# A change to a kernel

A Trainium2 kernel in raw Bass. Each change is traced through the code before it is run; then its result is given, and at the end why.

## The inputs

From the reference program:

~~~python
kernel_name = 'mk_vit_tower_d1_tok_img1024_r4_765c38'
~~~

The reference program's inputs, by name, type and shape:

~~~text
x: float32 [16, 3, 96, 96]
L0_tok_W: float32 [256, 768]
L0_tok_b: float32 [256]
L0_tok_class_token: float32 [1, 1, 256]
L0_tok_pos_embedding: float32 [1, 37, 256]
L0_attn_Wq: float32 [256, 1024]
L0_attn_bq: float32 [1024]
L0_attn_Wk: float32 [256, 1024]
L0_attn_bk: float32 [1024]
L0_attn_Wv: float32 [256, 1024]
L0_attn_bv: float32 [1024]
L0_attn_Wo: float32 [1024, 256]
L0_attn_bo: float32 [256]
L0_ffn_router_w: float32 [256, 8]
L0_ffn_router_b: float32 [8]
L0_ffn_w1: float32 [8, 256, 1024]
L0_ffn_b1: float32 [8, 1024]
L0_ffn_w2: float32 [8, 1024, 256]
L0_ffn_b2: float32 [8, 256]
~~~

## The kernel

This version passes the check below. Parts that the changes do not touch are left out, as marked.

~~~python
from contextlib import ExitStack
import concourse.bass as bass
from concourse import mybir
IMAGES, CHANNELS, SIDE, PATCH = 16, 3, 96, 16
GRID = SIDE // PATCH
SEQ = GRID * GRID + 1
TOKENS = IMAGES * SEQ
D = 256
DC = D // 128
PATCH_IN = CHANNELS * PATCH * PATCH
PC = PATCH_IN // 128
HEADS, HD = 16, 64
PAIRS = HEADS * HD // 128
EXPERTS, HIDDEN = 8, 1024
HC = HIDDEN // 128
CAP = -(-TOKENS * 5 // (EXPERTS * 4))
SLOTS = EXPERTS * CAP
HALF_SLOTS = SLOTS // 2
EMB_ROWS = SEQ + 2
LOW_ROWS = 64
ALL_ROWS = 112
TILES = [(s, min(128, TOKENS - s)) for s in range(0, TOKENS, 128)]
NT = len(TILES)
PER = 3
AT = [(s, min(PER * SEQ, TOKENS - s)) for s in range(0, TOKENS, PER * SEQ)]
W3 = PER * SEQ
HALF = TOKENS // 2
EPS = 1e-5
BIG = 2.0 ** 126
WARM_UP = 10
SPLIT = 2
RB_ROWS = 65
C_ID, C_EPS, C_TRI, C_ONE, C_SLOT, C_EXP, C_ML, C_MR, C_TOK, C_SPARE, C_END = 0, 128, 136, 264, 392, 488, 496, 608, 720, 730, 736
ROWS = 96
PARTS = 2 * EXPERTS + 2
def build(nc, patches, wT, emb, consts, wq, wk, wv, bqk, bv, wo, bo, rw, rb, w1, b1, w2, b2, out):
    f32, f32r, bf16, u32 = mybir.dt.float32, mybir.dt.float32r, mybir.dt.bfloat16, mybir.dt.uint32
    ALU, ACT, AX = mybir.AluOpType, mybir.ActivationFunctionType, mybir.AxisListType
    ctx = ExitStack()
    with ctx:
        def sem(name):
            return ctx.enter_context(nc.semaphore(name))
        arena = ctx.enter_context(nc.sbuf_tensor("arena", [128, 212736 // 4], f32))
        base = nc.sbuf_base - 212736
        at = [base]
        def region(n_bytes):
            start = at[0]
            at[0] += -(-n_bytes // 32) * 32
            assert at[0] <= base + 212736
            return start
        def sb(name, shape, dt, offset=None):
            n_bytes = 2 if dt == bf16 else 4
            for n in shape[1:]:
                n_bytes *= n
            return nc.alloc_sbuf_tensor_at(name, shape, dt, offset=region(n_bytes) if offset is None else offset)
        EXPERT_BYTES = 4 * (DC * HIDDEN + HC * D)
# ... lines 57 to 95 left out
        w1_sb = [sb(f"w1_{e}", [128, DC, HIDDEN], f32, slot_at[e]) for e in range(EXPERTS)]
# ... lines 97 to 121 left out
        b1_sb = sb("b1_sb", [128, EXPERTS, HC], f32)
# ... lines 123 to 132 left out
        first = sb("first", [128, NT, EXPERTS], f32)
# ... lines 134 to 152 left out
        bank = [ctx.enter_context(nc.psum_tensor(f"bank{i}", [128, 512], f32)) for i in range(8)]
# ... lines 154 to 160 left out
        def sems(names):
            return [sem(n) for n in names.split()]
# ... lines 163 to 173 left out
        V_ORDER = [(0, 0), (1, 0), (0, 1), (1, 1)] + [(t, half) for t in range(2, NT) for half in range(2)]
        (patch_mm, ln_T, v_mm, qk_mm, scores_mm, e_T, pv_mm, wo_mm, router_mm, count_mm, dispatch_mm, gate_mm,
         gate_T, up_mm, down_mm) = sems(
            "patch_mm ln_T v_mm qk_mm scores_mm e_T pv_mm wo_mm router_mm count_mm dispatch_mm gate_mm "
            "gate_T up_mm down_mm")
        warm_mm = sem("warm_mm")
        rb_zero, rb_high_ready, rb_low_ready, rb_ready = sems("rb_zero rb_high_ready rb_low_ready rb_ready")
        (h_ready, std_ready, lnT_hi_ready, lnT_ready, qk0_ready, exp_ready, oT_ready, gate_exp_ready,
         xe0_ready, gate_rows_ready, gelu_table, gelu_ready) = sems(
            "h_ready std_ready lnT_hi_ready lnT_ready qk0_ready exp_ready oT_ready gate_exp_ready "
            "xe0_ready gate_rows_ready gelu_table gelu_ready")
        (zeros_ready, wo_hi_ready, oT_lo_ready, bf_ready, stats_ready, mv_ready, rstd_ready, ln_ready, lnT_lo_ready, w_hi_ready, v_ready, qk1_ready,
         max_ready, inv_ready, eT_ready, h2_ready, top_ready, top_at_ready, first_ready, chosen_ready, logits_ready,
         slot_ready, p_ready, shifted_ready, gate_sum_ready, gate_inv_ready, gates_ready, gate_hi_ready,
         gate_lo_ready, xe1_ready, slot_gate_hi_ready, slot_gate_ready, hidden_hi_ready, hidden_ready) = sems(
            "zeros_ready wo_hi_ready oT_lo_ready bf_ready stats_ready mv_ready rstd_ready ln_ready lnT_lo_ready w_hi_ready v_ready qk1_ready "
            "max_ready inv_ready eT_ready h2_ready top_ready top_at_ready first_ready chosen_ready logits_ready "
            "slot_ready p_ready shifted_ready gate_sum_ready gate_inv_ready gates_ready gate_hi_ready "
            "gate_lo_ready xe1_ready slot_gate_hi_ready slot_gate_ready hidden_hi_ready hidden_ready")
        (token_no_ready, token_low_ready, token_ready, spare_ready, row_found_ready, row_at_ready, y_gated, y_blank, row_blank_ready, b2_gated) = sems(
            "token_no_ready token_low_ready token_ready spare_ready row_found_ready row_at_ready y_gated y_blank row_blank_ready b2_gated")
        zero_ready, w_lo_ready, hb_ready, norm_ready, x_hi_ready, x_lo_ready, upto_ready, w2_hi_ready, w2_lo0_ready, w2_lo1_ready, wo_lo_ready = sems(
            "zero_ready w_lo_ready hb_ready norm_ready x_hi_ready x_lo_ready upto_ready w2_hi_ready w2_lo0_ready w2_lo1_ready wo_lo_ready")
        V_BANKS, QK_BANKS, LATE_QK_BANK = [0, 1, 2], [3, 4, 7], 7
        EMBED_BANKS = range(NT)
        E_BANKS = [4, 5]
        WO_BANKS = [7, 7, 0, 7, 3]
        LNT2_BANKS = [1, 5, 1, 5, 5]
        ROUTER_BANKS = [4, 2, 4, 3, 4]
        LOGIT_COLS, COUNT_COLS = slice(0, EXPERTS), slice(EXPERTS, 2 * EXPERTS)
        XE_BANKS = [[0, 1], [2, 7]]
        GATE_BANKS = [3, 2]
        UP_BANKS, HIDDEN_BANKS, DOWN_BANKS = [4, 7], [0, 1], [5, 6]
        def lnT_bank(i):
            return bank[5 + i % 2 if i < NT else LNT2_BANKS[i - NT]]
        def out_bank(g):
            return bank[7 if g == 6 else 6]
        def score_bank(g, b):
            return bank[2 * (g % 2) + b]
        GROUPS = [(0, len(AT) - 1)] + [(0, a) for a in range(len(AT) - 1)] + [(1, a) for a in range(len(AT))]
        NG = len(GROUPS)
        QK_UNITS = [(pair, which, half) for pair in range(PAIRS // 2) for which in range(2) for half in range(2)]
        QK_UNITS += [(pair, which, half) for half in range(2) for pair in range(PAIRS // 2, PAIRS) for which in range(2)]
        EARLY = len(QK_UNITS) // 2 + 1
        LATE_PLACES = [(0, 1), (0, 2), (0, 1), (0, 1), (0, 1), (0, 1), (0, 1), (0,)]
        FIRST_LATE = len(QK_UNITS) * 3 // 4 - EARLY
        LATE_AT = {}
        for s, places in enumerate(LATE_PLACES):
            for k in places:
                LATE_AT[s, k] = EARLY + len(LATE_AT)
        assert EARLY + len(LATE_AT) == len(QK_UNITS)
        WO_STEP = NG - 2
        LOW_LAST = (WO_STEP - 3,)
        SPLIT_STEPS = (WO_STEP - 2, WO_STEP - 1)
        W_PIECES = [(2, c, half) for half in range(2) for c in range(DC)]
        W_PIECES += [(i, c, half) for half in range(2) for i in range(2) for c in range(DC)]
        V_MOVES = []
        for t, (ts, tn) in enumerate(TILES):
            for a, (s, n) in enumerate(AT):
                lo, hi = max(s, ts), min(s + n, ts + tn)
                whole = lo + max(0, hi - lo) // 16 * 16
                V_MOVES += [(t, a, x, y) for x, y in ((lo, whole), (whole, hi)) if x < y]
        V_PIECES = 4
        WO_PIECES = 4
        def late_bank(k):
            return bank[6 if k in (1, 3) else LATE_QK_BANK]
        def late_unit(step, k):
            return LATE_AT.get((step, k))
        block = ctx.enter_context(nc.Block())
        @block.sync
        def _(sp):
            for i in range(2):
                cs = slice(i * PC // 2, (i + 1) * PC // 2)
                for t in range(SPLIT):
                    sp.dma_start(patches_sb[:, t, cs, :], patches[:, t, cs, :]).then_inc(half_in[t][i], 16)
            for t in range(SPLIT, NT):
                sp.dma_start(patches_sb[:, t, :, :], patches[:, t, :, :]).then_inc(patches_in[t], 16)
                if t == SPLIT:
                    sp.dma_start(const_sb[:, 0:C_TRI], consts[:, 0:C_TRI]).then_inc(ident_in, 16)
            sp.dma_start(const_sb[:, C_TRI:C_END], consts[:, C_TRI:C_END]).then_inc(const_in, 16)
            for i, w in ((2, wv), (0, wq), (1, wk)):
                sp.dma_start(w_raw[:, i, :, :], w.rearrange("(c p) n -> p c n", p=128)).then_inc(w_in[i], 16)
                if i == 2:
                    sp.dma_start(bv_sb[:, :], bv.unsqueeze(0).to_broadcast([128, 1024])).then_inc(bv_in, 16)
            sp.dma_start(wo_sb[:, :, :], wo.rearrange("(c p) n -> p c n", p=128)).then_inc(wo_in, 16)
            sp.dma_start(bqk_sb[:, :, :], bqk).then_inc(bqk_in, 16)
            sp.dma_start(bo_sb[:, :], bo.unsqueeze(0).to_broadcast([128, D])).then_inc(bo_in, 16)
            sp.dma_start(rw_sb[:, :, :], rw.rearrange("(c p) n -> p c n", p=128)).then_inc(router_in, 16)
            sp.dma_start(rb_sb[:, :], rb.unsqueeze(0).to_broadcast([128, EXPERTS])).then_inc(router_in, 16)
            sp.dma_start(b1_sb[:, :, :], b1).then_inc(b1_in, 16)
            def load_expert(e):
                sp.dma_start(w1_sb[e][:, :, :], w1[e].rearrange("(c p) n -> p c n", p=128)).then_inc(expert_in[e], 16)
                sp.dma_start(w2_sb[e][:, :, :], w2[e].rearrange("(c p) n -> p c n", p=128)).then_inc(expert_in[e], 16)
            for t, a, first_row, end_row in V_MOVES:
                sp.wait_ge(v_ready, V_ORDER.index((t, 1)) + 1)
                sp.dma_start(v_sb[first_row - AT[a][0]:end_row - AT[a][0], a, :],
                             v_rows[first_row - TILES[t][0]:end_row - TILES[t][0], t, :]).then_inc(v_grouped, 16)
            sp.wait_ge(v_grouped, 16 * len(V_MOVES))
            load_expert(0)
            sp.wait_ge(v_mm, 2 * NT)
            sp.wait_ge(qk_mm, len(QK_UNITS))
            load_expert(1)
            sp.dma_start(b2_sb[:, :, :], b2.unsqueeze(0).to_broadcast([CAP, EXPERTS, D])).then_inc(b2_in, 16)
            sp.wait_ge(pv_mm, NG)
            load_expert(2)
            sp.wait_ge(wo_mm, NT)
            load_expert(3)
            load_expert(4)
            def set_out(t):
                s, n = TILES[t]
                sp.wait_ge(h2_ready, t + 1)
                sp.dma_start(out[s:s + n, :], h_sb[0:n, t, :]).then_inc(out_set, 16)
            for t in range(NT):
                set_out(t)
            for e, used in ((5, 0), (6, 1), (7, 2)):
                sp.wait_ge(down_mm, used + 1)
                load_expert(e)
            sp.wait_ge(out_set, 16 * NT)
            sp.wait_ge(y_added, 16 * EXPERTS)
        @block.gpsimd
        def _(pool):
            pool.memset(logits[:, :, :], 0.0).then_inc(zero_ready, 1)
            pool.memset(top8[:, :, :], 0.0).then_inc(zero_ready, 1)
            pool.memset(first[:, :, :], 0.0).then_inc(zero_ready, 1)
            pool.memset(slot[:, :, :], 0.0).then_inc(zero_ready, 1)
            pool.memset(chosen[:, :, :], 0.0).then_inc(zero_ready, 1)
# ... lines 300 to 327 left out
            def low_x(t):
                n = TILES[t][1]
                pool.wait_ge(x_hi_ready, t + 1)
                pool.tensor_tensor(x_lo[0:n, t, :], ln_sb[0:n, (NT + t) % 3, :], x_hi[0:n, t, :].bitcast(f32),
                                   ALU.subtract).then_inc(x_lo_ready, 1)
            def sum_chosen(t):
                n = TILES[t][1]
                pool.wait_ge(chosen_ready, t + 1)
                if t == 0:
                    pool.tensor_copy(chosen_upto[:, 0, :], chosen[:, 0, :]).then_inc(upto_ready, 1)
                else:
                    pool.wait_ge(upto_ready, t)
                    pool.tensor_tensor(chosen_upto[:, t, :], chosen_upto[:, t - 1, :], chosen[:, t, :],
                                       ALU.add).then_inc(upto_ready, 1)
# ... lines 342 to 350 left out
            def low_w2(e):
                cs = slice(HC // 2, HC)
                pool.wait_ge(w2_hi_ready, 2 * e + 2)
                pool.tensor_tensor(w2_lo[e][:, cs, :], w2_sb[e][:, cs, :], w2_hi[e % 2][:, cs, :].bitcast(f32),
                                   ALU.subtract).then_inc(w2_lo1_ready, 1)
            def add_y(e):
                pool.wait_ge(y_gated, e + 1)
                if e == 0:
                    pool.wait_ge(row_at_ready, 1)
                    pool.wait_ge(out_set, 16 * NT)
                else:
                    pool.wait_ge(y_added, 16 * e)
                pool.indirect_dma_start(out[:, :], bass.IndirectOffsetOnAxis(ap=row_at[:, e:e + 1], axis=0),
                                        y_sb[:, e % 2, :], None, compute_op=ALU.add).then_inc(y_added, 16)
# ... lines 365 to 373 left out
        def _(act):
            for i in range(2):
                cs = slice(i * PC // 2, (i + 1) * PC // 2)
                act.dma_start(wT_sb[:, cs, :], wT[:, cs, :]).then_inc(wT_in[i], 16)
            act.dma_start(emb_sb[:, :], emb).then_inc(emb_in, 16)
            act.wait_ge(zeros_ready, 1)
            act.activation(warm[:, :], zeros_bf[0:1, 0:1], ACT.Sqrt).then_inc(sqrt_table, 1)
            def std_of(i):
                n = TILES[i % NT][1]
                act.wait_ge(mv_ready, i + 1)
                act.activation(std[0:n, i:i + 1], mean_var[0:n, i, 1:2], ACT.Sqrt, bias=eps[0:n, :]).then_inc(std_ready, 1)
            def copy_lnT(i):
                s, n = TILES[i % NT]
                act.wait_ge(ln_T, i + 1)
                src = lnT_bank(i)[:, 0:D].rearrange("p (c n) -> p c n", c=DC)[:, :, 0:n]
                if i < NT:
                    act.activation(lnT_hi[:, :, s:s + n], src, ACT.Copy).then_inc(lnT_hi_ready, 1)
                else:
                    act.activation(lnT_sb[:, :, s:s + n], src, ACT.Copy).then_inc(lnT_ready, 1)
            def weight_high(k):
                i, c, half = W_PIECES[k]
                cols = slice(half * 512, (half + 1) * 512)
                act.wait_ge(w_in[i], 16)
                act.activation(w_hi[:, i, c, cols], w_raw[:, i, c, cols], ACT.Copy).then_inc(w_hi_ready, 1)
# ... lines 398 to 400 left out
            def copy_h(t):
                n = TILES[t][1]
                act.wait_ge(ln_ready, t + 1)
                act.activation(h_sb[0:n, t, :], bank[EMBED_BANKS[t]][0:n, 0:D], ACT.Copy).then_inc(h_ready, 1)
            def high_patches(t):
                act.wait_ge(patches_in[t], 16)
                act.activation(split_hi[:, t - SPLIT, :, :], patches_sb[:, t, :, :], ACT.Copy).then_inc(split_hi_ready, 1)
# ... lines 408 to 443 left out
            for u in range(EARLY):
                pair, which, half = QK_UNITS[u]
                act.wait_ge(qk_mm, u + 1)
                act.activation((qT_sb, kT_sb)[which][:, pair, half * HALF:(half + 1) * HALF],
                               bank[QK_BANKS[u % 3]][:, 0:HALF], ACT.Identity,
                               bias=bqk_sb[:, which, pair:pair + 1]).then_inc(qk0_ready, 1)
            def exps(g, b):
                n = AT[GROUPS[g][1]][1]
                if g >= 2 and b == 0:
                    act.wait_ge(e_T, 2 * (g - 1))
                act.wait_ge(max_ready, 2 * g + b + 1)
                for j in range(4):
                    act.activation(e_sb[0:n, g % 2, b, j, 0:n], score_bank(g, b)[0:n, j * W3:j * W3 + n], ACT.Exp,
                                   bias=neg_max[0:n, g % 2, b, j:j + 1],
                                   accum_out=row_sum[0:n, g % 2, b, j:j + 1]).then_inc(exp_ready, 1)
            def copy_oT(g):
                o, a = GROUPS[g]
                s, n = AT[a]
                act.wait_ge(pv_mm, g + 1)
                act.activation(oT_hi[:, 4 * o:4 * o + 4, s:s + n],
                               out_bank(g)[:, 0:4 * W3].rearrange("p (j n) -> p j n", j=4)[:, :, 0:n],
                               ACT.Copy).then_inc(oT_ready, 1)
# ... lines 466 to 472 left out
            def high_x(t):
                n = TILES[t][1]
                act.wait_ge(ln_ready, NT + t + 1)
                act.activation(x_hi[0:n, t, :], ln_sb[0:n, (NT + t) % 3, :], ACT.Copy).then_inc(x_hi_ready, 1)
            def copy_logits(t):
                n = TILES[t][1]
                act.wait_ge(top_at_ready, t + 1)
                act.activation(logits[0:n, t, :], bank[ROUTER_BANKS[t]][0:n, LOGIT_COLS], ACT.Copy).then_inc(logits_ready, 1)
# ... lines 481 to 499 left out
            def high_w2(e, halves=(0, 1)):
                act.wait_ge(expert_in[e], 32)
                if e == 0:
                    act.wait_ge(wo_mm, NT)
                elif e == 1:
                    act.wait_ge(dispatch_mm, 2 * NT)
                    act.wait_ge(x_lo_ready, NT)
                else:
                    act.wait_ge(down_mm, e - 1)
                for k in halves:
                    cs = slice(k * HC // 2, (k + 1) * HC // 2)
                    act.activation(w2_hi[e % 2][:, cs, :], w2_sb[e][:, cs, :], ACT.Copy).then_inc(w2_hi_ready, 1)
            std_of(NT + 4)
            high_w2(0, (0,))
# ... lines 514 to 518 left out
            act.wait_ge(shifted_ready, 1)
            act.activation(gate_exp[:, :, :], shifted[:, :, :], ACT.Exp).then_inc(gate_exp_ready, 1)
            act.wait_ge(b1_in, 16)
            act.activation(warm[:, :], b1_sb[0:1, 0, 0:1], ACT.Gelu).then_inc(gelu_table, 1)
            for half in range(2):
                act.wait_ge(dispatch_mm, 2 * NT - 1 + half)
                act.activation(xe_sb[:, 0, 4 * half:4 * half + 4, :],
                               bank[XE_BANKS[0][half]][:, 0:HALF_SLOTS].rearrange("p (e c) -> p e c", e=4),
                               ACT.Copy).then_inc(xe0_ready, 1)
                if half == 0:
                    high_w2(0, (1,))
            def gate_b2(e):
                if e == 0:
                    act.wait_ge(b2_in, 16)
                    act.wait_ge(slot_gate_ready, 1)
                act.activation(b2_sb[:, e, :], b2_sb[:, e, :], ACT.Copy, scale=slot_gate[:, e:e + 1])\
                   .then_inc(b2_gated, 1)
            for e in range(EXPERTS):
                for q in range(2):
                    act.wait_ge(up_mm, 2 * e + q + 1)
                    if e >= 1:
                        act.wait_ge(hidden_ready, 2 * (e - 1) + q + 1)
                    else:
                        act.wait_ge(xe0_ready, q + 1)
                    for k in range(4):
                        c = 4 * q + k
                        act.activation(bank[HIDDEN_BANKS[q]][:, k * CAP:(k + 1) * CAP],
                                       bank[UP_BANKS[q]][:, k * CAP:(k + 1) * CAP], ACT.Gelu, bias=b1_sb[:, e, c:c + 1]).then_inc(gelu_ready, 1)
                if e == 1:
                    for half in range(2):
                        act.wait_ge(gate_mm, half + 1)
                        act.activation(gate_rows[:, 4 * half:4 * half + 4, :],
                                       bank[GATE_BANKS[half]][0:PARTS, 0:HALF_SLOTS].rearrange("p (e c) -> p e c", e=4),
                                       ACT.Copy).then_inc(gate_rows_ready, 1)
                if e >= 2:
                    gate_b2(e - 1)
                if e + 1 < EXPERTS:
                    high_w2(e + 1)
                if e == 1:
                    gate_b2(0)
            gate_b2(EXPERTS - 1)
        @block.vector
        def _(dve):
            def moments(i):
                t = i % NT
                n = TILES[t][1]
                src = bank[EMBED_BANKS[t]][0:n, 0:D] if i < NT else h_sb[0:n, t, :]
                dve.bn_stats(stats[0:n, i, :], src).then_inc(stats_ready, 1)
                dve.wait_ge(stats_ready, i + 1)
                dve.bn_aggr(mean_var[0:n, i, :], stats[0:n, i, :]).then_inc(mv_ready, 1)
            def normalise(i):
                t = i % NT
                n = TILES[t][1]
                dve.wait_ge(std_ready, i + 1)
                dve.reciprocal(rstd[0:n, i:i + 1], std[0:n, i:i + 1]).then_inc(rstd_ready, 1)
                dve.wait_ge(rstd_ready, i + 1)
                if i >= 3:
                    dve.wait_ge(ln_T, i - 2)
                if i >= NT + 3:
# ... lines 578 to 581 left out
            def lnT_low(t):
                s, n = TILES[t]
                dve.wait_ge(lnT_hi_ready, t + 1)
                dve.tensor_tensor(lnT_lo[:, :, s:s + n],
                                  lnT_bank(t)[:, 0:D].rearrange("p (c n) -> p c n", c=DC)[:, :, 0:n],
                                  lnT_hi[:, :, s:s + n].bitcast(f32), ALU.subtract).then_inc(lnT_lo_ready, 1)
            dve.memset(zeros_bf[:, :], 0.0).then_inc(zeros_ready, 1)
            for i in range(2):
                cs = slice(i * PC // 2, (i + 1) * PC // 2)
                dve.wait_ge(wT_in[i], 16)
                dve.tensor_copy(wT_hi[:, cs, :], wT_sb[:, cs, :]).then_inc(wT_hi_ready, 1)
                dve.wait_ge(wT_hi_ready, i + 1)
                dve.tensor_tensor(wT_lo[:, cs, :], wT_sb[:, cs, :], wT_hi[:, cs, :].bitcast(f32), ALU.subtract)\
# ... lines 595 to 620 left out
            for k in range(WO_PIECES):
                cs = slice(k * PAIRS // WO_PIECES, (k + 1) * PAIRS // WO_PIECES)
                dve.tensor_copy(wo_hi[:, cs, :], wo_sb[:, cs, :]).then_inc(wo_hi_ready, 1)
            def row_max(g, b):
                n = AT[GROUPS[g][1]][1]
                dve.wait_ge(scores_mm, 2 * g + b + 1)
                if g >= 2:
                    dve.wait_ge(exp_ready, 8 * (g - 2) + 4 * (b + 1))
                dve.tensor_reduce(neg_max[0:n, g % 2, b, :],
                                  score_bank(g, b)[0:n, 0:4 * W3].rearrange("p (j n) -> p j n", j=4)[:, :, 0:n],
                                  AX.X, ALU.max, negate=True).then_inc(max_ready, 1)
            def copy_eT(g, halves=(0, 1)):
                n = AT[GROUPS[g][1]][1]
                if g >= 2:
                    dve.wait_ge(pv_mm, g - 1)
                for b in halves:
                    dve.wait_ge(e_T, 2 * g + b + 1)
                    dve.tensor_copy(eT_sb[0:n, g % 2, b, :, 0:n],
                                    bank[E_BANKS[b]][0:n, 0:4 * W3].rearrange("p (j n) -> p j n", j=4)[:, :, 0:n])\
                       .then_inc(eT_ready, 1)
            def inverse_sums(g, b):
                n = AT[GROUPS[g][1]][1]
                dve.wait_ge(exp_ready, 8 * g + 4 * (b + 1))
                if g >= 2:
                    dve.wait_ge(norm_ready, 2 * (g - 2) + b + 1)
                dve.reciprocal(row_inv[0:n, g % 2, b, :], row_sum[0:n, g % 2, b, :]).then_inc(inv_ready, 1)
            def low_oT(g):
                o, a = GROUPS[g]
                s, n = AT[a]
                dve.wait_ge(oT_ready, g + 1)
                dve.tensor_tensor(oT_lo[:, 4 * o:4 * o + 4, s:s + n],
                                  out_bank(g)[:, 0:4 * W3].rearrange("p (j n) -> p j n", j=4)[:, :, 0:n],
                                  oT_hi[:, 4 * o:4 * o + 4, s:s + n].bitcast(f32), ALU.subtract).then_inc(oT_lo_ready, 1)
            def late_qk(u):
                if u is not None:
                    pair, which, half = QK_UNITS[u]
                    dve.wait_ge(qk_mm, u + 1)
                    dve.tensor_scalar((qT_sb, kT_sb)[which][:, pair, half * HALF:(half + 1) * HALF],
                                      late_bank(u - EARLY)[:, 0:HALF], bqk_sb[:, which, pair:pair + 1], None,
                                      ALU.add).then_inc(qk1_ready, 1)
# ... lines 661 to 675 left out
            def residual(t):
                s, n = TILES[t]
                dve.wait_ge(wo_mm, t + 1)
                dve.wait_ge(hb_ready, t + 1)
                dve.tensor_tensor(h_sb[0:n, t, :], h_sb[0:n, t, :], bank[WO_BANKS[t]][0:n, 0:D], ALU.add)\
                   .then_inc(h2_ready, 1)
                dve.wait_ge(h2_ready, t + 1)
                moments(NT + t)
            def early_max(step):
                return len(AT) < step <= WO_STEP
# ... lines 686 to 742 left out
            def choose(t):
# ... lines 744 to 753 left out
                dve.scalar_tensor_tensor(chosen[0:n, t, :], expert_no[0:n, :], top_at[0:n, t, 1:2],
                                         first[0:n, t, :], ALU.is_equal, ALU.add).then_inc(chosen_ready, 1)
            def place(t):
                n = TILES[t][1]
                dve.wait_ge(count_mm, t + 1)
                dve.wait_ge(chosen_ready, t + 1)
                dve.tensor_tensor(slot[0:n, t, :], bank[ROUTER_BANKS[t]][0:n, COUNT_COLS], chosen[0:n, t, :],
                                  ALU.mult).then_inc(slot_ready, 1)
                dve.wait_ge(slot_ready, t + 1)
                step = EXPERTS if t < NT - 1 else EXPERTS // 2
                for e in range(0, EXPERTS, step):
                    dve.tensor_tensor(p_sb[0:n, t, e:e + step, :], slot_no[0:n, :].unsqueeze(1).to_broadcast([n, step, CAP]),
                                      slot[0:n, t, e:e + step].unsqueeze(2).to_broadcast([n, step, CAP]),
                                      ALU.is_equal).then_inc(p_ready, 1)
# ... lines 768 to 805 left out
            def slot_gates():
                dve.wait_ge(gate_T, 1)
                picked = bank[GATE_BANKS[0]][0:CAP, 0:EXPERTS * PARTS]
                dve.tensor_copy(slot_gate_hi[:, :], picked[:, 0::PARTS + 1]).then_inc(slot_gate_hi_ready, 1)
                dve.tensor_copy(token_low[:, :], picked[:, 2 * EXPERTS::PARTS]).then_inc(token_low_ready, 1)
                dve.wait_ge(slot_gate_hi_ready, 1)
                dve.tensor_tensor(slot_gate[:, :], slot_gate_hi[:, :], picked[:, EXPERTS::PARTS + 1], ALU.add)\
                   .then_inc(slot_gate_ready, 1)
                dve.wait_ge(token_low_ready, 1)
                dve.tensor_tensor(token[:, :], token_low[:, :], picked[:, 2 * EXPERTS + 1::PARTS], ALU.add)\
                   .then_inc(token_ready, 1)
                dve.wait_ge(token_ready, 1)
                dve.tensor_scalar(spare_row[:, :], token[:, :], 0.0, spare[0:CAP, :], ALU.is_equal, ALU.mult)\
                   .then_inc(spare_ready, 1)
                dve.wait_ge(spare_ready, 1)
                dve.scalar_tensor_tensor(row_found[:, :], token[:, :], -1.0, spare_row[:, :], ALU.add, ALU.add)\
                   .then_inc(row_found_ready, 1)
                dve.wait_ge(row_found_ready, 1)
                dve.wait_ge(row_blank_ready, 1)
                dve.tensor_copy(row_at[0:CAP, :], row_found[:, :]).then_inc(row_at_ready, 1)
            def split_hidden(e):
                for q in range(2):
                    cs = slice(q * HC // 2, (q + 1) * HC // 2)
                    dve.wait_ge(gelu_ready, 8 * e + 4 * (q + 1))
                    if e >= 2:
                        dve.wait_ge(down_mm, e - 1)
                    hidden = bank[HIDDEN_BANKS[q]][:, 0:4 * CAP].rearrange("p (k c) -> p k c", k=4)
                    dve.tensor_copy(hidden_hi[:, e % 2, cs, :], hidden).then_inc(hidden_hi_ready, 1)
                    dve.wait_ge(hidden_hi_ready, 2 * e + q + 1)
                    dve.tensor_tensor(hidden_lo[:, e % 2, cs, :], hidden, hidden_hi[:, e % 2, cs, :].bitcast(f32),
                                      ALU.subtract).then_inc(hidden_ready, 1)
            def low_w2(e):
                cs = slice(0, HC // 2)
                dve.wait_ge(w2_hi_ready, 2 * e + 1)
                dve.tensor_tensor(w2_lo[e][:, cs, :], w2_sb[e][:, cs, :], w2_hi[e % 2][:, cs, :].bitcast(f32),
                                  ALU.subtract).then_inc(w2_lo0_ready, 1)
            dve.memset(y_sb[64:ROWS, :, :], 0.0).then_inc(y_blank, 1)
            low_w2(0)
            split_hidden(0)
            dve.tensor_scalar(row_at[:, :], ones[0:ROWS, 0:EXPERTS], spare[0:ROWS, :], -1.0, ALU.mult, ALU.add)\
               .then_inc(row_blank_ready, 1)
            for e in range(EXPERTS):
                if e + 1 < EXPERTS:
                    split_hidden(e + 1)
                if e == 0:
                    low_w2(1)
                    slot_gates()
                    dve.wait_ge(y_blank, 1)
                dve.wait_ge(down_mm, e + 1)
                dve.wait_ge(b2_gated, e + 1)
                if e >= 2:
                    dve.wait_ge(y_added, 16 * (e - 1))
                dve.scalar_tensor_tensor(y_sb[0:CAP, e % 2, :], bank[DOWN_BANKS[e % 2]][0:CAP, 0:D], slot_gate[:, e:e + 1],
                                         b2_sb[:, e, :], ALU.mult, ALU.add).then_inc(y_gated, 1)
                if e + 2 < EXPERTS:
                    low_w2(e + 2)
        @block.tensor
        def _(pe):
            mm = pe.matmul
            def embed_half(t, half):
                n = TILES[t][1]
                dst = bank[EMBED_BANKS[t]][0:n, 0:D]
                pe.wait_ge(half_in[t][half], 16)
                pe.wait_ge(wT_in[half], 16)
                for c in range(half * PC // 2, (half + 1) * PC // 2):
                    mm(dst, patches_sb[:, t, c, 0:n], wT_sb[:, c, :], start=c == 0, stop=False)
            def embed(t):
                n = TILES[t][1]
# ... lines 874 to 878 left out
                for c in range(PC):
                    mm(dst, hi[:, c, :], wT_hi[:, c, :], start=c == 0, stop=False)
                    mm(dst, hi[:, c, :], wT_lo[:, c, :], start=False, stop=False)
                if t == SPLIT:
                    pe.wait_ge(split_lo0_ready, 1)
# ... lines 884 to 887 left out
            def add_rows(t):
                s, n = TILES[t]
                dst = bank[EMBED_BANKS[t]][0:n, 0:D]
                mm(dst, sel_r[:, s:s + n], emb_parts[:, :], start=False, stop=True).then_inc(patch_mm, 1)
            def transpose_ln(i):
                t = i % NT
# ... lines 894 to 903 left out
                for c in range(DC):
                    last = pe.transpose(lnT_bank(i)[:, c * 128:c * 128 + n], ln_sb[0:n, i % 3, c * 128:(c + 1) * 128],
                                        ident[0:n, 0:n])
                last.then_inc(ln_T, 1)
            def project_v(u):
                t, half = V_ORDER[u]
# ... lines 910 to 916 left out
                for c in range(DC):
                    parts = ((lnT_hi, w_hi[:, 2, c, cols]), (lnT_hi, wv_lo[:, c, cols]), (lnT_lo, w_hi[:, 2, c, cols]))
                    for k, (x, w) in enumerate(parts):
                        last = mm(bank[V_BANKS[u % 3]][0:n, :], x[:, c, s:s + n], w,
                                  start=c == 0 and k == 0, stop=c == DC - 1 and k == 2)
                last.then_inc(v_mm, 1)
            def project_qk(u):
                if u is None:
# ... lines 925 to 941 left out
                for c in range(DC):
                    hi, lo = w_hi[:, which, c, rows], wqk_lo[pair // 4][:, which, c, lo_rows]
                    for k, (w, x) in enumerate(((hi, lnT_hi), (hi, lnT_lo), (lo, lnT_hi))):
                        last = mm(dst, w, x[:, c, tokens], start=c == 0 and k == 0, stop=c == DC - 1 and k == 2)
                last.then_inc(qk_mm, 1)
            pe.wait_ge(zeros_ready, 1)
            for _ in range(WARM_UP):
                last = mm(bank[7][:, :], zeros_bf[:, 0:128], zeros_bf[:, :], start=True, stop=True)
            last.then_inc(warm_mm, 1)
            for half in range(2):
                for t in range(SPLIT):
# ... lines 953 to 976 left out
            def scores(g):
# ... lines 978 to 987 left out
                for j in range(4):
                    for b, rows in enumerate(both):
                        last = mm(score_bank(g, b)[0:n, j * W3:j * W3 + n], qT_sb[rows, 4 * o + j, s:s + n],
                                  kT_sb[rows, 4 * o + j, s:s + n], start=not masked, stop=j == 3 or not masked)
                        if j == 3:
                            last.then_inc(scores_mm, 1)
            def transpose_e(g, halves=(0, 1)):
                n = AT[GROUPS[g][1]][1]
                for b in halves:
                    pe.wait_ge(norm_ready, 2 * g + b + 1)
                    if g >= 1:
                        pe.wait_ge(eT_ready, 2 * (g - 1) + b + 1)
                    for j in range(4):
                        last = pe.transpose(bank[E_BANKS[b]][0:n, j * W3:j * W3 + n], e_sb[0:n, g % 2, b, j, 0:n],
                                            ident[0:n, 0:n])
                    last.then_inc(e_T, 1)
            def weigh_v(g):
                o, a = GROUPS[g]
# ... lines 1006 to 1013 left out
                for j in range(4):
                    for b in range(2):
                        head = 2 * (4 * o + j) + b
                        last = mm(out_bank(g)[64 * b:64 * b + 64, j * W3:j * W3 + n],
                                  v_sb[0:n, a, head * HD:(head + 1) * HD], eT_sb[0:n, g % 2, b, j, 0:n],
                                  start=True, stop=True)
                last.then_inc(pv_mm, 1)
            def project_out(t, part):
                s, n = TILES[t]
# ... lines 1023 to 1036 left out
                if part == 1:
                    last.then_inc(wo_mm, 1)
            def route(t):
                s, n = TILES[t]
# ... lines 1041 to 1050 left out
                for c in range(DC):
                    mm(dst, lnT_sb[:, c, s:s + n], rw_sb[:, c, :], start=c == 0, stop=False)
                mm(dst, ones_bf[0:RB_ROWS, 0:n], rb_parts[:, :], start=False, stop=True).then_inc(router_mm, 1)
            def count(t):
                n = TILES[t][1]
                pe.wait_ge(logits_ready, t + 1)
                pe.wait_ge(chosen_ready, t + 1)
                dst = bank[ROUTER_BANKS[t]][0:n, COUNT_COLS]
                if t:
                    pe.wait_ge(upto_ready, t)
                    mm(dst, ones_bf[:, 0:n], chosen_upto[:, t - 1, :], start=True, stop=False)
                mm(dst, upto_bf[0:n, 0:n], chosen[0:n, t, :], start=t == 0, stop=True).then_inc(count_mm, 1)
            def dispatch(t, halves=(0, 1)):
                n = TILES[t][1]
                pe.wait_ge(x_lo_ready, t + 1)
                for half in halves:
                    pe.wait_ge(p_ready, t + 1 if t < NT - 1 else t + 1 + half)
                    for c in range(DC):
                        for part in (x_hi, x_lo):
                            last = mm(bank[XE_BANKS[c][half]][:, 0:HALF_SLOTS], part[0:n, t, c * 128:(c + 1) * 128],
                                      p_sb[0:n, t, 4 * half:4 * half + 4, :].rearrange("p e c -> p (e c)"),
                                      start=t == 0 and part is x_hi, stop=t == NT - 1 and part is x_lo)
                    last.then_inc(dispatch_mm, 1)
            def slot_gate_rows():
                pe.wait_ge(slot_ready, NT)
                pe.wait_ge(gate_lo_ready, 1)
                pe.wait_ge(token_no_ready, 1)
                for half in range(2):
                    for t, (s, n) in enumerate(TILES):
                        last = mm(bank[GATE_BANKS[half]][0:PARTS, 0:HALF_SLOTS], gate_parts[0:n, t, :],
                                  p_sb[0:n, t, 4 * half:4 * half + 4, :].rearrange("p e c -> p (e c)"),
                                  start=t == 0, stop=t == NT - 1)
                    last.then_inc(gate_mm, 1)
            def slot_gate_cols():
                pe.wait_ge(gate_rows_ready, 2)
                for e in range(EXPERTS):
                    last = pe.transpose(bank[GATE_BANKS[0]][0:CAP, e * PARTS:(e + 1) * PARTS], gate_rows[:, e, :],
                                        ident[0:PARTS, 0:PARTS])
                last.then_inc(gate_T, 1)
            for step in range(NG):
                if step == 0:
# ... lines 1092 to 1145 left out
            project_out(4, 1)
            transpose_ln(NT + 3)
            count(2)
            pe.wait_ge(slot_ready, 2)
            pe.wait_ge(h2_ready, 4)
            pe.wait_ge(lnT_ready, 3)
            dispatch(0)
            route(3)
            dispatch(1, (0,))
            transpose_ln(NT + 4)
            dispatch(1, (1,))
            route(4)
            count(3)
            dispatch(2)
            dispatch(3, (0,))
            count(4)
            dispatch(3, (1,))
            dispatch(4)
            def up(e):
                pe.wait_ge(expert_in[e], 32)
                if e % 4 == 0:
                    pe.wait_ge(xe0_ready, e // 4 + 1)
                    pe.wait_ge(xe1_ready, e // 4 + 1)
                for q in range(2):
                    if e >= 1:
                        pe.wait_ge(gelu_ready, 8 * (e - 1) + 4 * (q + 1))
                    elif q == 0:
                        pe.wait_ge(slot_ready, NT)
                    else:
                        pe.wait_ge(xe1_ready, 2)
                    for k in range(4):
                        hc = 4 * q + k
                        for c in range(DC):
                            last = mm(bank[UP_BANKS[q]][:, k * CAP:(k + 1) * CAP], w1_sb[e][:, c, hc * 128:(hc + 1) * 128],
                                      xe_sb[:, c, e, :], start=c == 0, stop=c == DC - 1)
                    last.then_inc(up_mm, 1)
            def down(e):
                if e == 1:
                    pe.wait_ge(oT_lo_ready, NG)
                if e >= 2:
                    pe.wait_ge(y_gated, e - 1)
                for c in range(HC):
                    if c % (HC // 2) == 0:
                        k = c // (HC // 2)
                        pe.wait_ge(hidden_ready, 2 * e + k + 1)
                        pe.wait_ge((w2_lo0_ready, w2_lo1_ready)[k], e + 1)
                    hi, lo = hidden_hi[:, e % 2, c, :], hidden_lo[:, e % 2, c, :]
                    for k, (x, w) in enumerate(((hi, w2_hi[e % 2]), (hi, w2_lo[e]), (lo, w2_hi[e % 2]))):
                        last = mm(bank[DOWN_BANKS[e % 2]][0:CAP, 0:D], x, w[:, c, :],
                                  start=c == 0 and k == 0, stop=c == HC - 1 and k == 2)
                last.then_inc(down_mm, 1)
            up(0)
            up(1)
            slot_gate_rows()
            down(0)
            slot_gate_cols()
            for e in range(1, EXPERTS):
                if e + 1 < EXPERTS:
                    up(e + 1)
                down(e)
def constants():
    import numpy as np
    c = np.zeros((128, C_END), np.float32)
    c[:, C_ID:C_ID + 128] = np.eye(128)
    c[:, C_TRI:C_TRI + 128] = np.triu(np.ones((128, 128)))
    c[:, C_ONE:C_ONE + 128] = 1.0
    c[:, C_SLOT:C_SLOT + CAP] = np.arange(1, CAP + 1)
    c[:, C_EXP:C_EXP + EXPERTS] = np.arange(EXPERTS)
    c[:, C_EPS] = EPS
    for t in range(NT):
        c[:, C_TOK + 2 * t] = np.arange(1, 129)
        c[:, C_TOK + 2 * t + 1] = 128 * t
    c[:, C_SPARE] = TOKENS + 1 + np.arange(128)
    for i in range(PER):
        mine = slice(i * SEQ, (i + 1) * SEQ)
        for row in (i, 64 + i):
            c[row, C_ML:C_ML + W3][mine] = 1.0
            c[row, C_MR:C_MR + W3] = -BIG
            c[row, C_MR:C_MR + W3][mine] = 0.0
    sel = np.zeros((EMB_ROWS, SEQ), np.float32)
    for i in range(SEQ):
        sel[i, i] = 1.0
        sel[SEQ if i else SEQ + 1, i] = 1.0
    return c, sel
def kernel(x, L0_tok_W, L0_tok_b, L0_tok_class_token, L0_tok_pos_embedding, L0_attn_Wq, L0_attn_bq, L0_attn_Wk,
# ... lines 1231 to 1259 left out
    args = [nc.dram_tensor(k, a.shape, mybir.dt.from_np(a.dtype), kind="ExternalInput").ap() for k, a in arrays.items()]
    out = nc.dram_tensor("out", (TOKENS + ROWS, D), mybir.dt.float32, kind="ExternalOutput").ap()
# ... lines 1262 to 1265 left out
~~~

## The check

Each version is built for the chip and then run in the instruction-level simulator with its race detector on. The run must end, and the outputs must be finite and agree with the reference within bounds. A version can fail by a data race, a semaphore race, a deadlock, NaN or inf, wrong values, a read of memory that it has not written, or a refusal by the build. The simulator fills memory that was never written with NaN and refuses most reads of bytes that still belong to an earlier tile.

## Change 1, to the kernel above

~~~diff
--- before.py
+++ after.py
@@ -203,7 +203,8 @@
         LOGIT_COLS, COUNT_COLS = slice(0, EXPERTS), slice(EXPERTS, 2 * EXPERTS)
         XE_BANKS = [[0, 1], [2, 7]]
         GATE_BANKS = [3, 2]
-        UP_BANKS, HIDDEN_BANKS, DOWN_BANKS = [4, 7], [0, 1], [5, 6]
+        HIDDEN_PIECES = [[(0, 4), (4, 8)]] * (EXPERTS - 1) + [[(0, 4), (4, 6), (6, 8)]]
+        UP_BANKS, HIDDEN_BANKS, DOWN_BANKS = [4, 7, 3], [0, 1, 2], [5, 6]
         def lnT_bank(i):
             return bank[5 + i % 2 if i < NT else LNT2_BANKS[i - NT]]
         def out_bank(g):
@@ -534,29 +535,32 @@
                 act.activation(b2_sb[:, e, :], b2_sb[:, e, :], ACT.Copy, scale=slot_gate[:, e:e + 1])\
                    .then_inc(b2_gated, 1)
             for e in range(EXPERTS):
-                for q in range(2):
-                    act.wait_ge(up_mm, 2 * e + q + 1)
+                if e == EXPERTS - 1:
+                    gate_b2(e - 1)
+                    gate_b2(e)
+                for i, (first, end) in enumerate(HIDDEN_PIECES[e]):
+                    q = first // 4
+                    act.wait_ge(up_mm, 2 * e + i + 1)
                     if e >= 1:
                         act.wait_ge(hidden_ready, 2 * (e - 1) + q + 1)
                     else:
                         act.wait_ge(xe0_ready, q + 1)
-                    for k in range(4):
-                        c = 4 * q + k
-                        act.activation(bank[HIDDEN_BANKS[q]][:, k * CAP:(k + 1) * CAP],
-                                       bank[UP_BANKS[q]][:, k * CAP:(k + 1) * CAP], ACT.Gelu, bias=b1_sb[:, e, c:c + 1]).then_inc(gelu_ready, 1)
+                    for c in range(first, end):
+                        k = c - first
+                        act.activation(bank[HIDDEN_BANKS[i]][:, k * CAP:(k + 1) * CAP],
+                                       bank[UP_BANKS[i]][:, k * CAP:(k + 1) * CAP], ACT.Gelu, bias=b1_sb[:, e, c:c + 1]).then_inc(gelu_ready, 1)
                 if e == 1:
                     for half in range(2):
                         act.wait_ge(gate_mm, half + 1)
                         act.activation(gate_rows[:, 4 * half:4 * half + 4, :],
                                        bank[GATE_BANKS[half]][0:PARTS, 0:HALF_SLOTS].rearrange("p (e c) -> p e c", e=4),
                                        ACT.Copy).then_inc(gate_rows_ready, 1)
-                if e >= 2:
+                if 2 <= e < EXPERTS - 1:
                     gate_b2(e - 1)
                 if e + 1 < EXPERTS:
                     high_w2(e + 1)
                 if e == 1:
                     gate_b2(0)
-            gate_b2(EXPERTS - 1)
         @block.vector
         def _(dve):
             def moments(i):
@@ -823,15 +827,16 @@
                 dve.wait_ge(row_found_ready, 1)
                 dve.wait_ge(row_blank_ready, 1)
                 dve.tensor_copy(row_at[0:CAP, :], row_found[:, :]).then_inc(row_at_ready, 1)
-            def split_hidden(e):
-                for q in range(2):
-                    cs = slice(q * HC // 2, (q + 1) * HC // 2)
-                    dve.wait_ge(gelu_ready, 8 * e + 4 * (q + 1))
+            def split_hidden(e, pieces=(0, 1)):
+                for i in pieces:
+                    first, end = HIDDEN_PIECES[e][i]
+                    cs = slice(first, end)
+                    dve.wait_ge(gelu_ready, 8 * e + end)
                     if e >= 2:
                         dve.wait_ge(down_mm, e - 1)
-                    hidden = bank[HIDDEN_BANKS[q]][:, 0:4 * CAP].rearrange("p (k c) -> p k c", k=4)
+                    hidden = bank[HIDDEN_BANKS[i]][:, 0:(end - first) * CAP].rearrange("p (k c) -> p k c", k=end - first)
                     dve.tensor_copy(hidden_hi[:, e % 2, cs, :], hidden).then_inc(hidden_hi_ready, 1)
-                    dve.wait_ge(hidden_hi_ready, 2 * e + q + 1)
+                    dve.wait_ge(hidden_hi_ready, 2 * e + i + 1)
                     dve.tensor_tensor(hidden_lo[:, e % 2, cs, :], hidden, hidden_hi[:, e % 2, cs, :].bitcast(f32),
                                       ALU.subtract).then_inc(hidden_ready, 1)
             def low_w2(e):
@@ -851,6 +856,8 @@
                     low_w2(1)
                     slot_gates()
                     dve.wait_ge(y_blank, 1)
+                if e == EXPERTS - 1:
+                    split_hidden(e, (2,))
                 dve.wait_ge(down_mm, e + 1)
                 dve.wait_ge(b2_gated, e + 1)
                 if e >= 2:
@@ -1161,22 +1168,24 @@
             count(4)
             dispatch(3, (1,))
             dispatch(4)
-            def up(e):
+            def up(e, pieces=(0, 1)):
                 pe.wait_ge(expert_in[e], 32)
                 if e % 4 == 0:
                     pe.wait_ge(xe0_ready, e // 4 + 1)
                     pe.wait_ge(xe1_ready, e // 4 + 1)
-                for q in range(2):
+                for i in pieces:
+                    first, end = HIDDEN_PIECES[e][i]
+                    q = first // 4
                     if e >= 1:
                         pe.wait_ge(gelu_ready, 8 * (e - 1) + 4 * (q + 1))
                     elif q == 0:
                         pe.wait_ge(slot_ready, NT)
                     else:
                         pe.wait_ge(xe1_ready, 2)
-                    for k in range(4):
-                        hc = 4 * q + k
+                    for hc in range(first, end):
+                        k = hc - first
                         for c in range(DC):
-                            last = mm(bank[UP_BANKS[q]][:, k * CAP:(k + 1) * CAP], w1_sb[e][:, c, hc * 128:(hc + 1) * 128],
+                            last = mm(bank[UP_BANKS[i]][:, k * CAP:(k + 1) * CAP], w1_sb[e][:, c, hc * 128:(hc + 1) * 128],
                                       xe_sb[:, c, e, :], start=c == 0, stop=c == DC - 1)
                     last.then_inc(up_mm, 1)
             def down(e):
@@ -1184,11 +1193,12 @@
                     pe.wait_ge(oT_lo_ready, NG)
                 if e >= 2:
                     pe.wait_ge(y_gated, e - 1)
+                first_chunks = [first for first, end in HIDDEN_PIECES[e]]
                 for c in range(HC):
+                    if c in first_chunks:
+                        pe.wait_ge(hidden_ready, 2 * e + first_chunks.index(c) + 1)
                     if c % (HC // 2) == 0:
-                        k = c // (HC // 2)
-                        pe.wait_ge(hidden_ready, 2 * e + k + 1)
-                        pe.wait_ge((w2_lo0_ready, w2_lo1_ready)[k], e + 1)
+                        pe.wait_ge((w2_lo0_ready, w2_lo1_ready)[c // (HC // 2)], e + 1)
                     hi, lo = hidden_hi[:, e % 2, c, :], hidden_lo[:, e % 2, c, :]
                     for k, (x, w) in enumerate(((hi, w2_hi[e % 2]), (hi, w2_lo[e]), (lo, w2_hi[e % 2]))):
                         last = mm(bank[DOWN_BANKS[e % 2]][0:CAP, 0:D], x, w[:, c, :],
@@ -1202,6 +1212,8 @@
             for e in range(1, EXPERTS):
                 if e + 1 < EXPERTS:
                     up(e + 1)
+                elif e == EXPERTS - 1:
+                    up(e, (2,))
                 down(e)
 def constants():
     import numpy as np
~~~

### Trace

1. The hunks, in the diff's order.
- Names: `HIDDEN_PIECES` is `[(0,4),(4,8)]` for experts 0 to 6 and `[(0,4),(4,6),(6,8)]` for expert 7. `UP_BANKS` gains bank 3 and `HIDDEN_BANKS` gains bank 2.
- ScalarE: `gate_b2(6)` and `gate_b2(7)` move ahead of expert 7's gelus. The gelu loop runs over pieces and touches `up_mm`, `hidden_ready` and `gelu_ready`.
- VectorE: `split_hidden` takes `pieces`, and its waits become `8 * e + end` and `2 * e + i + 1`. A call `split_hidden(e, (2,))` is added at e = 7.
- TensorE `up`: takes `pieces` and uses bank `UP_BANKS[i]`.
- TensorE `down`: its `hidden_ready` waits follow the first chunks of the pieces.
- TensorE loop: `up(e, (2,))` runs before `down(7)`.

2. Sizes. TOKENS = 16 * 37 = 592, so CAP = ceil(2960 / 32) = 93. Four chunks take 372 fp32 columns and two take 186, both under the 512 of a bank. The view `[:, 0:(end - first) * CAP]` with `k=end - first` gives 4 x 93 or 2 x 93, matching the `cs` slice of `hidden_hi`. No SBUF is added.

3. Names. Does `first` hide the tensor `first`? The loop in the ScalarE function makes it local to that whole function. The printed users of the tensor are the GpSimd memset and VectorE's `choose`. In VectorE and TensorE the new `first` is local to `split_hidden`, `up` or a comprehension. No printed ScalarE line uses the tensor; some ScalarE lines are left out. Nothing shown breaks.

4. `up_mm`. Experts 0 to 6 give two increments each, reaching 14. `up(7)`, called at loop trip e = 6 with the default pieces, gives 15 and 16; `up(7, (2,))` gives 17. ScalarE waits `2 * e + i + 1`: 1, 2 at e = 0; 7, 8 at e = 3; 15, 16, 17 at e = 7. Each value is met only by the matmul group that fills the bank about to be read.

5. `gelu_ready`. Every expert still gives eight increments. Expert 7 gives 57 to 64, and `8 * e + end` asks for 60, 62, 64. Chunk c is column block `k = c - first` of its bank. For (6, 8), `up` writes blocks 0 and 1 of bank 3, ScalarE moves them to blocks 0 and 1 of bank 2, and VectorE puts them in `hidden_hi[:, 1, 6:8, :]`. The bias stays `b1_sb[:, e, c:c + 1]`. All eight chunks are covered once.

6. `hidden_hi_ready` and `hidden_ready`. Both reach 14 after expert 6, then 15, 16, 17. VectorE's own wait asks 15, 16, 17. `down(0)` asks 1 at c = 0 and 2 at c = 4. `down(7)` asks 15 at c = 0, 16 at c = 4 and 17 at c = 6. The w2 waits remain at c = 0 and c = 4, with index `c // 4` and value 8.

7. Are expert 7's bank reuses guarded? In `up`, piece 0 waits gelu 52 before bank 4. Piece 1 waits 56 before bank 7, after ScalarE's last read of expert 6 there. ScalarE waits `hidden_ready` 13 before writing bank 0 and 14 before bank 1, so VectorE has finished expert 6's reads. Piece 2 also waits 14, which is placed for VectorE's reads of bank 1; bank 2's own history comes next.

8. Bank 2 history. As `XE_BANKS[1][0]` it was evacuated before `xe1_ready`, on which `up` waits. As `GATE_BANKS[1]`, `slot_gate_rows` wrote it and ScalarE read it at e = 1 behind `gate_mm`. That read signals `gate_rows_ready`, and `slot_gate_cols` waits for 2 of it before TensorE goes on to the work that ends in `up_mm` 17. ScalarE waits for 17 before its first gelu into bank 2. The earlier accesses are ordered.

9. Bank 3 history. TensorE writes it in `slot_gate_rows`, ScalarE reads it, TensorE transposes into it behind `gate_rows_ready` 2, and VectorE reads it in `slot_gates`. Can a VectorE read still be open when `up(7, (2,))` writes? The `slot_gate_hi`, `token_low` and `token` reads have waits behind them on VectorE. The `slot_gate` add has none on its own semaphore there, but `gate_b2(0)` waits `slot_gate_ready` and VectorE waits `b2_gated` 1 before the first `y_gated`. `down(2)` waits `y_gated` 1. Every reader is finished before the new write.

10. Collisions inside expert 7. The Trainium skill's PSUM page says two engines on one bank and quadrant raise an error even at disjoint columns. At 62 VectorE reads bank 1 while ScalarE may start piece 2, which reads bank 3 and writes bank 2. VectorE touches bank 2 only at 64. TensorE has finished bank 3 at `up_mm` 17 and then works in `DOWN_BANKS[1]` = 6. VectorE may still read bank 5 for expert 6. No shared bank remains.

11. Accumulation flags. Each block in bank 3 is a closed pair, start at c = 0 and stop at c = 1. A start clears the bank's written bits, not data, and no other group is open in bank 3. The `down(7)` group opens in bank 6, so `up(7, (2,))` cannot disturb it.

12. Does splitting expert 7 over two calls make a cycle?
- TensorE: up(7) pieces 0 and 1, down(6), up(7) piece 2, down(7).
- ScalarE: `high_w2(7)` needs `down_mm` 6, then gate 6, gate 7, then gelus at `up_mm` 15, 16, 17.
- VectorE at e = 6: split_hidden(7) pieces 0 and 1 at gelu 60 and 62, then `down_mm` 7, then y(6). At e = 7: gelu 64, then `down_mm` 8.

Gelus 57 to 62 need `up_mm` 16 only, issued before `down(6)`. `down(6)` needs `hidden_ready` 14 and `y_gated` 5, both earlier on VectorE. Piece 2 needs gelu 56. `down(7)` needs `y_gated` 6, given at VectorE's e = 5. The chain ends.

13. `b2_gated`. The order was 0, 1, ..., 7: 0 at e = 1, then e - 1, then 7. Now `2 <= e < 7` gives 1 to 5, and e = 7 gives 6 and 7. The order and the total of 8 stand, so `b2_gated >= e + 1` still names expert e. Each call scales its own column once, behind waits already passed for `b2_in` and `slot_gate_ready`.

14. Do the later reads of `w1_sb[7]` and `xe_sb` by piece 2 meet a new writer? `load_expert(7)` is the last load. Even before the change, no wait held VectorE's `low_w2(7)` behind `up(7)`, so a passing layout cannot overlap `w2_lo[7]` with `w1_sb[7]`. The `hidden` half 1 being written is expert 5's, used while `xe_sb` was live, and it is guarded by `down_mm` 6. No overwrite is found.

15. Operands. The new ScalarE access is fp32 PSUM to PSUM and the new VectorE access is one PSUM input to SBUF, forms already used with the other banks.

16. Weighing. No count, bank or order fails in the printed lines. The riskiest new access is TensorE's write of bank 3 for chunks 6 and 7; `pe.wait_ge(y_gated, e - 1)` in the earlier `down` calls closes it against `slot_gates`. The small remainder is the shadowed name `first` in left-out ScalarE lines. The forecast is a pass.

Verdict before the run: it passes the check (chance of passing: 92 in 100).

### Result

The version passed the check.

## Why change 1 passed

A near version failed with a data race:

~~~text
PsumBankConflict: PSUM bank conflict (core 0): PE WRITE(bank7) and the earlier Activation READ(bank7) both use PSUM bank 7, partitions 0-31, and nothing orders them: the earlier instruction is Activation instruction #279 and engine PE is only synchronized with Activation instructions through #268.
Prior Instruction I-897 : ACT Activation out=[dt.float32@bank1_set+93:[[512, 128], [1, 93]]] in=[dt.float32@bank7_set+93:[[512, 128], [1, 93]], dt.float32@b1_sb_126_set+61:[[64, 128], [1, 1]], 1, 0] func=ActivationFunctionType.Gelu  update:S[gelu_ready]++1
[cut]
~~~

From that version to this one:

~~~diff
--- before.py
+++ after.py
@@ -204,6 +204,6 @@
         XE_BANKS = [[0, 1], [2, 7]]
         GATE_BANKS = [3, 2]
-        UP_BANKS, HIDDEN_BANKS, DOWN_BANKS = [4, 7], [0, 1], [5, 6]
         HIDDEN_PIECES = [[(0, 4), (4, 8)]] * (EXPERTS - 1) + [[(0, 4), (4, 6), (6, 8)]]
+        UP_BANKS, HIDDEN_BANKS, DOWN_BANKS = [4, 7, 3], [0, 1, 2], [5, 6]
         def lnT_bank(i):
             return bank[5 + i % 2 if i < NT else LNT2_BANKS[i - NT]]
@@ -547,7 +547,7 @@
                         act.wait_ge(xe0_ready, q + 1)
                     for c in range(first, end):
-                        k = c % 4
-                        act.activation(bank[HIDDEN_BANKS[q]][:, k * CAP:(k + 1) * CAP],
-                                       bank[UP_BANKS[q]][:, k * CAP:(k + 1) * CAP], ACT.Gelu, bias=b1_sb[:, e, c:c + 1]).then_inc(gelu_ready, 1)
+                        k = c - first
+                        act.activation(bank[HIDDEN_BANKS[i]][:, k * CAP:(k + 1) * CAP],
+                                       bank[UP_BANKS[i]][:, k * CAP:(k + 1) * CAP], ACT.Gelu, bias=b1_sb[:, e, c:c + 1]).then_inc(gelu_ready, 1)
                 if e == 1:
                     for half in range(2):
@@ -835,6 +835,5 @@
                     if e >= 2:
                         dve.wait_ge(down_mm, e - 1)
-                    hidden = bank[HIDDEN_BANKS[first // 4]][:, first % 4 * CAP:((end - 1) % 4 + 1) * CAP]\
-                        .rearrange("p (k c) -> p k c", k=end - first)
+                    hidden = bank[HIDDEN_BANKS[i]][:, 0:(end - first) * CAP].rearrange("p (k c) -> p k c", k=end - first)
                     dve.tensor_copy(hidden_hi[:, e % 2, cs, :], hidden).then_inc(hidden_hi_ready, 1)
                     dve.wait_ge(hidden_hi_ready, 2 * e + i + 1)
@@ -1185,7 +1184,7 @@
                         pe.wait_ge(xe1_ready, 2)
                     for hc in range(first, end):
-                        k = hc % 4
+                        k = hc - first
                         for c in range(DC):
-                            last = mm(bank[UP_BANKS[q]][:, k * CAP:(k + 1) * CAP], w1_sb[e][:, c, hc * 128:(hc + 1) * 128],
+                            last = mm(bank[UP_BANKS[i]][:, k * CAP:(k + 1) * CAP], w1_sb[e][:, c, hc * 128:(hc + 1) * 128],
                                       xe_sb[:, c, e, :], start=c == 0, stop=c == DC - 1)
                     last.then_inc(up_mm, 1)
~~~

The tightest place is expert 7's second half, now made in two TensorE groups. Chunks (4, 6) go to bank 7 and chunks (6, 8) to bank 3, because `up` writes `bank[UP_BANKS[i]]` and `UP_BANKS` is `[4, 7, 3]`. ScalarE may still be reading bank 7 for chunks 4 and 5 when TensorE issues `up(e, (2,))`: that call's only wait on ScalarE is `gelu_ready` 8 * 6 + 8 = 56, expert 6's last gelu.

The near version used `bank[UP_BANKS[q]]` with `q = first // 4` = 1 for both pieces. Its message shows this: a PE write of bank 7 against an `ActivationFunctionType.Gelu` reading bank 7 at column 93, block 1, into bank 1. The bias offset 61 is 7 * 8 + 5, so expert 7, chunk 5. PE was synchronized with Activation only through #268, and the read is #279. Different columns of one bank did not help; the PSUM page guards by bank and quadrant.

Bank 3 is free by then: ScalarE's gate read is behind `gate_rows_ready` 2, and VectorE's reads in `slot_gates` precede the first `y_gated`, which `down(2)` awaits. On the output side, bank 2 keeps ScalarE's piece 2 writes off bank 1, which VectorE may be reading.

On a chip. No chip run of this version is shown, and a pass in the simulator leaves that open.

The trace in hindsight. The forecast was right. Steps 7 to 10 decide it: they trace banks 2 and 3, and separate the engines by bank. Step 10 does not spell out that TensorE's piece 2 would meet ScalarE's bank 7 reads without bank 3, which is the near version's fault. Step 14 is loosely worded where it says "The `hidden` half 1 being written is expert 5's". `split_hidden(7)` writes half 7 % 2 = 1, which expert 5 filled last, and the values written are expert 7's; the guard `down_mm` 6 is right. Steps 3 and 14 rested on left-out lines, the shadowed `first` and the slot layout; the pass settles both for the simulator.

To carry over. When one PSUM group is split so that its second part is issued while another engine may still read the first, check that the parts use different banks on both the input and output side, and that each added bank's earlier readers are awaited.
